# A change to a kernel

A Trainium2 kernel in raw Bass. Each change is traced through the code before it is run; then its result is given, and at the end why.

## The inputs

From the reference program:

~~~python
kernel_name = 'mk_sandwich_d1_jaxref_r8_dc7ed8'
~~~

The reference program's inputs, by name, type and shape:

~~~text
L0_attn_x: float32 [16, 256, 128]
L0_attn_Wq: float32 [8, 128, 16]
L0_attn_bq: float32 [8, 16]
L0_attn_Wk: float32 [8, 128, 16]
L0_attn_bk: float32 [8, 16]
L0_attn_Wv: float32 [8, 128, 16]
L0_attn_bv: float32 [8, 16]
L0_attn_Wc2q: float32 [8, 16, 8]
L0_attn_bc2q: float32 [8, 8]
L0_attn_Wo: float32 [128, 128]
L0_attn_bo: float32 [128]
L0_attn_g1: float32 [128]
L0_attn_beta1: float32 [128]
L0_attn_g2: float32 [128]
L0_attn_beta2: float32 [128]
L0_attn_W1: float32 [128, 512]
L0_attn_b1: float32 [512]
L0_attn_Wm: float32 [512, 8]
L0_attn_bm: float32 [8]
L0_attn_Wqo: float32 [8, 512]
L0_attn_bqo: float32 [512]
L0_attn_W2: float32 [512, 128]
L0_attn_b2: float32 [128]
L0_ffn_gate_w: float32 [128, 8]
L0_ffn_w1: float32 [8, 128, 512]
L0_ffn_b1: float32 [8, 512]
L0_ffn_w2: float32 [8, 512, 128]
L0_ffn_b2: float32 [8, 128]
~~~

## The kernel

This version passes the check below. Parts that the changes do not touch are left out, as marked.

~~~python
import itertools
from contextlib import ExitStack
import concourse.bass as bass
from concourse import mybir
F32 = mybir.dt.float32
BF16 = mybir.dt.bfloat16
FP16 = mybir.dt.float16
I32 = mybir.dt.int32
ALU = mybir.AluOpType
ACT = mybir.ActivationFunctionType
AX_X = mybir.AxisListType.X
AX_XY = mybir.AxisListType.XY
P = 128
PI = 3.141592653589793
LN_EPS = 1e-05
# ... lines 16 to 25 left out
):
    NB, S, C = x_d.shape
# ... lines 28 to 30 left out
    NE, _, EF = ew1.shape
    assert C == P and H * HD == P and S == 2 * P and FF == 4 * P and EF == 4 * P
    TPB = S // P
    NT = NB * TPB
    GT = 4
    NG = NT // GT
    NH = 2
    GH = NG // NH
    TH = NT // NH
# ... lines 40 to 42 left out
    EC = EF // P
# ... lines 44 to 49 left out
    TS = 256
    RS = TS // P
    XS = (NT * P - NE) // TS
    NS = XS + NE
    RB = NT * P // TS + 1
    NBLK = RB * NE // 2 + 1
    ROW = C + 5
    assert UW == 1024 and H * NQ * 2 == P
    ctx = ExitStack()
    with ctx:
        def sb(name, shape, dt=F32):
            return ctx.enter_context(nc.sbuf_tensor(name, shape, dt))
        def sem(name):
            return ctx.enter_context(nc.semaphore(name))
        ps = ctx.enter_context(nc.psum_tensor("ps", [P, 8, 512], F32))
# ... lines 65 to 68 left out
        arena = sb("arena", [P, 13 * 512])
# ... lines 70 to 72 left out
        srow = projf[:, 0:NT * ROW].rearrange("p (t n) -> p t n", t=NT)
# ... lines 74 to 90 left out
        def setup(*dims):
# ... lines 92 to 96 left out
            assert s_off[0] <= 8 * UW
# ... lines 98 to 102 left out
        def last_batches(*dims):
# ... lines 104 to 108 left out
            assert l_off[0] <= 15 * S
# ... lines 110 to 116 left out
        rt = arena[:, 0:6 * NT * NE].rearrange("p (a t e) -> p a t e", a=6, t=NT)
        q_off = [6 * NT * NE]
        def late(n):
            v = arena[:, q_off[0]:q_off[0] + n]
# ... lines 121 to 128 left out
        assert q_off[0] <= 13 * 512
        mv_all = sb("mv_all", [P, 2, NT])
        zrow = sb("zrow", [P, ROW])
        u_bias = sb("u_bias", [P, P])
        n2 = sb("n2", [P, NT, 2 * H])
        inv = sb("inv", [P, NT, 2 * H])
        late_s = sb("late_s", [P, 2496])
        qm = late_s[:, 0:8 * TH * NQ].rearrange("p (h k t n) -> p h k t n", h=NH, k=4, t=TH)
        tl = late_s[:, 1024:1024 + 20 * NT].rearrange("p (k t) -> p k t", k=20)
        ex = late_s[:, 1664:1664 + NT * NX].rearrange("p (t n) -> p t n", t=NT)
        lx = late_s[:, 1984:1984 + 2 * NT * NE].rearrange("p (k t e) -> p k t e", k=2, t=NT)
        wuv, b_row, b_perm = (late_s[:, 256 * i:256 * i + 256].rearrange("p (a n) -> p a n", a=2) for i in range(3))
        b_row, b_perm = b_row[0:1], b_perm[0:1]
        vb = sb("vb", [P, NT, H * VW + 16])
# ... lines 143 to 150 left out
        ident = sb("ident", [P, P])
# ... lines 152 to 160 left out
        xs_d = nc.dram_tensor("sorted_rows", [NBLK * TS, ROW], F32).ap()
# ... lines 162 to 176 left out
        d2 = sb("d2", [P, NT])
        mean_at = sb("mean_at", [P, GH, 32])
        std0 = sb("std0", [P, NT])
        xnT = sb("xnT", [P, NT * P])
        stats = sb("stats", [P, GT, 6])
        mv = sb("mv", [P, GT, 2])
        mhalf = sb("mhalf", [P, NT])
# ... lines 184 to 199 left out
        tok_id = sb("tok_id", [P, NT])
        rs = sb("rs", [P, 8, NT])
        sl_i = sb("sl_i", [P, NT], I32)
# ... lines 203 to 209 stand in the diff
        qk32 = [early(F32, 2, S) for i in range(2)]
        qk_rest = early(F32, 2, S)
        parts = [early(BF16, 6, S) for i in range(2)]
# ... lines 213 to 217 left out
        m_d = nc.dram_tensor("m_parts", [2, H, S], BF16).ap()
        hsum = sb("hsum", [P, TPB, H])
        small = sb("small", [P, 8])
# ... lines 221 to 241 stand in the diff
        NLIST = FULL + 1
        fidx_f = sb("fidx_f", [P, DEPTH, RS])
        fidx = sb("fidx", [P, DEPTH, RS], I32)
        fst = sb("fst", [P, 2, RS, 10])
        tile_list = sb("tile_list", [P, 2])
        ar_b = arena[:, :].bitcast(BF16)
# ... lines 248 to 255 left out
        xn_ready, xnT_ps, xnT_ready, uv_ps, u_out, v_out = (sem("p_" + n) for n in "xn xnT_ps xnT uv_ps u_out v_out".split())
        qk_ps, qk_out, qk_split = (sem("a_" + n) for n in "qk_ps qk_out qk_split".split())
        u_split = sem("a_u_split")
        m_split, m_put, m_in, turn_ps, turn_out = (sem("a_" + n) for n in "m_split m_put m_in turn_ps turn_out".split())
        qk_put, u_put, qk_in, u_in = ([sem(f"a_{n}{i}") for i in range(k)] for n, k in
                                                   (("qk_put", 2), ("u_put", 2), ("qk_in", 3), ("u_in", 2)))
        stacks_set, wuv_ready, qkw_ready, flag_mins = (sem("a_" + n) for n in "stacks_set wuv qkw flag_mins".split())
# ... lines 263 to 267 left out
        dve_own = sem("dve_own")
        pool_own = sem("pool_own")
        bd_loaded = sem("bd_loaded")
        post_loaded = sem("post_loaded")
# ... lines 272 to 292 left out
        step = {n: sem("c_" + n) for n in (
            "zero at_ps aT y_ps y xg ysq p1 acc acT va ra qe q8 tanh ang cos sa qe_ps qeT z_ps zsq t tsq "
            "tred tx dot vb rb vc rc s1 x2c vd rd xr ids").split()}
# ... lines 296 to 305 stand in the diff
        g_mask = sem("g_mask")
        g_ps = sem("g_ps")
        g_min = sem("g_min")
# ... lines 309 to 316 left out
        def rows(g, lo, hi):
            return srow[:, g * GT:(g + 1) * GT, lo:hi]
        def t_of(g):
            return u_sb[:, g * GT:(g + 1) * GT, :]
        def over_c(v):
            return v.unsqueeze(2).to_broadcast([P, GT, C])
# ... lines 323 to 330 left out
        PARTS = [slice(0, 2 * GT), slice(2 * GT, NT)]
# ... lines 332 to 334 left out
        def y_of(g):
            if g == NG - 1:
                return gb[:, 1, :, :].rearrange("p t n -> p (t n)")
            return projf[:, NT * ROW + g * GT * P:NT * ROW + (g + 1) * GT * P]
# ... lines 339 to 385 left out
        def either(eng, body):
            eng.wait_ge(flag_ready, 1)
            v = eng.value_load(flag[0:1, 0:1], min_val=0, max_val=1)
# ... lines 389 to 393 left out
        def _(sp):
# ... lines 395 to 407 left out
            sp.dma_start(wm_sb[:, :, :], Wm.rearrange("(c p) n -> p c n", p=P)).then_inc(post_loaded, 16)
            sp.dma_start(b1c[:, :], b1.rearrange("(c p) -> p c", p=P), allow_slow_non_contiguous=True).then_inc(post_loaded, 16)
            sp.dma_start(bm_row[:, :], bm.rearrange("(a n) -> a n", a=1)).then_inc(post_loaded, 16)
            sp.dma_start(b2_row[:, :], b2.rearrange("(a n) -> a n", a=1)).then_inc(post_loaded, 16)
            sp.dma_start(wo_sb[:, :], Wo).then_inc(post_loaded, 16)
            for i, v in enumerate((bo, g1, beta1, g2, beta2)):
                sp.dma_start(vec_bc[:, i, :], v.partition_broadcast(P)).then_inc(post_loaded, 16)
            sp.dma_start(gw_sb[:, :], gate_w).then_inc(post_loaded, 16)
            for v, o in ((beta2, vecs[:, NE:NE + 1]), (bo, vecs[:, NE + 1:NE + 2]), (g1, cols[:, 0:1]), (g2, cols[:, 1:2]),
# ... lines 417 to 423 stand in the diff
                sp.dma_start(wqo9[NQ:NQ + 1, :], bqo.rearrange("(a n) -> a n", a=1)).then_inc(post_loaded, 16)
                sp.dma_start(w2_sb[:, :, :], W2.rearrange("(c p) n -> p c n", p=P)).then_inc(post_loaded, 16)
            def put_qk(b):
# ... lines 427 to 468 left out
            def zeros(n):
                lo = z_at[0]
                z_at[0] += n
                sp.dma_start(zv[:, lo:lo + n, :], zrow[:, :].unsqueeze(1).to_broadcast([P, n, ROW])).then_inc(z_stored, 16)
# ... lines 473 to 501 left out
            batches(sp, body, False)
            left = NBLK * RS - z_at[0]
            for i in range(4):
# ... lines 505 to 516 stand in the diff
                j = s % DEPTH
                e = sp.value_load(exp_i[0:1, 0, s:s + 1], min_val=0, max_val=NE - 1)
                sp.wait_ge(fs["y_ps"], s - DEPTH + 1)
                sp.dma_start(fw1[j], ew1[bass.ds(e, 1)].rearrange("e c f -> (e c) f")).then_inc(f_w[j], 16)
                sp.dma_start(fw2[j], ew2[bass.ds(e, 1)].rearrange("e (c p) n -> p (e c) n", p=P)).then_inc(f_w[j], 16)
            sp.wait_ge(step["x2c"], GH)
# ... lines 523 to 531 stand in the diff
        def _(pool):
            nc.gpsimd.memset(bdiag[:, :], 0.0).then_inc(zeros_ready, 1)
            nc.gpsimd.memset(ident[:, :], 0.0).then_inc(consts_ready, 1)
            nc.gpsimd.memset(ident_b[:, :], 0.0).then_inc(consts_ready, 1)
            nc.gpsimd.memset(ident_h[:, :], 0.0).then_inc(consts_ready, 1)
            pool.wait_ge(consts_ready, 3)
            for m in (ident, ident_b, ident_h):
# ... lines 539 to 590 left out
            def split_u(b):
# ... lines 592 to 598 left out
                by = inv[:, b * TPB:(b + 1) * TPB, :].rearrange("p t (a h) -> p (t a) h", a=2).unsqueeze(2).to_broadcast([P, 2 * TPB, NQ, H])
# ... lines 600 to 627 left out
            pool_rstd(7)
            split_qk(1)
            root_out(0)
# ... lines 631 to 637 stand in the diff
                pool.wait_ge(unit_free, by_dve[last_of("max", b)])
                if b:
                    pool.wait_ge(turn_ps, turn_no["m", b - 1] + 1)
                m = mxs[:, b % 2, :, :]
                nc.gpsimd.tensor_copy(mtok[:, :, 0, :], m).then_inc(m_split, 1)
# ... lines 643 to 649 stand in the diff
                nc.gpsimd.tensor_copy(b1c_bc[:, :, :], b1c[:, :].unsqueeze(2).to_broadcast([P, FC, P])).then_inc(consts_ready, 1)
                nc.gpsimd.memset(wqoT[:, :, :], 0.0).then_inc(consts_ready, 1)
                nc.gpsimd.tensor_copy(be1_cols[:, :], cols[:, 2:3].to_broadcast([P, P])).then_inc(consts_ready, 1)
                nc.gpsimd.tensor_scalar(CE[:, 0:C], ident[:, :], -1.0 / C, None, ALU.add).then_inc(consts_ready, 1)
# ... lines 654 to 659 left out
            def body(b, par, first, last, slow):
# ... lines 661 to 667 left out
                nc.gpsimd.tensor_tensor(xb, xb, mv_all[:, 0, b * TPB:(b + 1) * TPB].unsqueeze(2).to_broadcast([P, TPB, C]), ALU.subtract)
# ... lines 669 to 680 left out
            nc.gpsimd.tensor_copy(srow[:, :, C + 1], tok_id[:, :]).then_inc(step["ids"], 1)
            for to, pattern, base in ((side, [[0, NE // 2], [-2, 2]], 1),
                                      (row_from, [[RB * TS, NE // 2], [RB * TS - 1, 2]], 0),
# ... lines 684 to 703 left out
            def scatter(k, lo=None, hi=None):
                if lo is None:
                    lo, hi = (NK + RS * (k - 1), NK + RS * k)
                for t in range(lo, hi):
                    if t % TH == 0:
                        pool.wait_ge(rsem["i"], t // TH + 1)
                        pool.wait_ge(step["xr"], t // TH + 1)
                    if t % GT == 0:
                        pool.wait_ge(step["x2c"], t // GT + 1)
                    nc.gpsimd.indirect_dma_start(xs_d, bass.IndirectOffsetOnAxis(ap=sl_i[:, t:t + 1], axis=0),
                                                 srow[:, t, 0:ROW], None).then_inc(scat[k], 16)
            out2 = out.rearrange("b s c -> (b s) c")
            def f_rstd(s):
                pool.wait_ge(fs["var"], s + 1)
                nc.gpsimd.tensor_tensor(fst[:, s % 2, :, 9], fst[:, s % 2, :, 8], mhalf[:, 0:RS], ALU.pow).then_inc(fs["r"], 1)
            def f_store(s):
                j = s % DEPTH
                pool.wait_ge(fs["idx"], s + 1)
                pool.wait_ge(fs["res"], s + 1)
                for t in range(RS):
                    nc.gpsimd.indirect_dma_start(out2, bass.IndirectOffsetOnAxis(ap=fidx[:, j, t:t + 1], axis=0),
                                                 fres[j][:, t, :], None, bounds_check=NT * P - 1,
# ... lines 726 to 730 left out
            for s in range(NS):
# ... lines 732 to 734 left out
            f_store(NS - 1)
        @block.scalar
        def _(act):
# ... lines 738 to 751 left out
            def x_norm(g):
# ... lines 753 to 755 left out
                for i in range(GT):
                    t = g * GT + i
                    v = nc.scalar.activation(xn[g % 2][:, i, :], x_all[:, t, :], ACT.Identity, bias=d2[:, t:t + 1], scale=mv_all[:, 1, t:t + 1])
# ... lines 759 to 855 left out
            def turn(g):
                act.wait_ge(step["at_ps"], g + 1)
                if g >= 2:
                    act.wait_ge(step["y_ps"], g - 1)
# ... lines 860 to 873 left out
            def cos(h):
                act.wait_ge(step["ang"], h + 1)
                nc.scalar.activation(qm[:, h, 3, :, :], qm[:, h, 1, :, :], ACT.Sin, bias=halfpi[:, 0:1], scale=-2 * PI).then_inc(step["cos"], 1)
# ... lines 877 to 904 left out
            def dot_x(g):
# ... lines 906 to 910 left out
                for i in range(GT):
                    t = g * GT + i
                    dx = nc.scalar.activation(ysq[1][:, i * P:(i + 1) * P], tx[g % 2][:, i * P:(i + 1) * P], ACT.Identity,
                                              accum_out=tl[:, 17, t:t + 1])
                dx.then_inc(step["dot"], 1)
            def exps(h):
                act.wait_ge(rsem["e"], h + 1)
                d = rt[:, 1, h * TH:(h + 1) * TH, :]
                nc.scalar.activation(d, d, ACT.Exp).then_inc(rsem["s"], 1)
# ... lines 920 to 927 left out
            for g in range(NG):
                if g == NG - 1:
                    tanh(0)
                square_y(g)
                if g + 2 < NG:
# ... lines 933 to 976 left out
            dot_x(6)
            dot_x(7)
            half_root(6, 7, step["vd"], step["rd"], 1)
# ... lines 980 to 987 stand in the diff
                    xr = nc.scalar.activation(fxr[s % 2][:, t, :], frow[j][:, t, 0:C], ACT.Identity, bias=frow[j][:, t, C + 4:C + 5],
                                              scale=frow[j][:, t, C + 2:C + 3])
                xr.then_inc(fs["xr"], 1)
# ... lines 991 to 1012 stand in the diff
                act.dma_start(fw2[s], ew2[bass.ds(e, 1)].rearrange("e (c p) n -> p (e c) n", p=P)).then_inc(f_w[s], 16)
            nc.scalar.activation(hT[:, 5:6], mhalf[:, 0:1], ACT.Gelu)
            act.wait_ge(step["x2c"], GH + 1)
            act.wait_ge(rsem["x"], 3)
# ... lines 1017 to 1022 left out
            f_xT(1)
            first_weights(3)
            f_gelu(0)
            first_weights(4)
# ... lines 1027 to 1033 stand in the diff
                if s + 2 < NS:
# ... lines 1035 to 1041 stand in the diff
            pe.sem_inc(h_tr, 1)
            def turn_x(g):
                pe.wait_ge(xn_ready, g + 1)
                if g >= 2:
                    pe.wait_ge(xnT_ready, g - 1)
                for i in range(GT):
                    mm = nc.tensor.transpose(ps[:, 6 + g % 2, i * P:(i + 1) * P], xn[g % 2][:, i, :], ident[:, :])
# ... lines 1049 to 1090 left out
            def unit(kind, b1, n):
                k = unit_no[kind, b1, n]
                if k >= 3:
# ... lines 1094 to 1100 stand in the diff
                    nc.tensor.matmul(o[:, 336:336 + NQ], b1c_bc[:, i, :], wm_sb[:, i, :], start=(i == 0), stop=False)
                nc.tensor.matmul(o[:, 336:336 + NQ], one[:, :], bm_row[:, :], start=False, stop=True)
                for i in range(2):
                    nc.tensor.transpose(o[:, i * P:(i + 1) * P], w1_sb[:, i * P:(i + 1) * P], ident[:, :])
                for i in range(FC):
                    nc.tensor.transpose(o[:, 256 + i * 16:256 + i * 16 + NQ + 1], wqo9[:, i * P:(i + 1) * P], ident[0:NQ + 1, 0:NQ + 1])
                nc.tensor.matmul(o[:, 320:321], wo_sb[:, :], bv_col[:, :], start=True, stop=True).then_inc(unit_ready, 1)
            def weights_2():
                o = unit(*weights_unit(2))
                weights_taken(pe, 1)
                for i in range(2, FC):
                    nc.tensor.transpose(o[:, (i - 2) * P:(i - 1) * P], w1_sb[:, i * P:(i + 1) * P], ident[:, :])
# ... lines 1113 to 1133 left out
            for i in range(2):
                mm = nc.tensor.transpose(ps[:, 4, i * P:(i + 1) * P], wraw[:, i, :], ident[:, :])
# ... lines 1136 to 1153 left out
            for g in range(NG):
# ... lines 1155 to 1157 left out
                if g + 2 < NG:
# ... lines 1159 to 1170 left out
            for i in range(2):
                mm = nc.tensor.matmul(ps[0:1, 7, i * P:(i + 1) * P], small[:, 4 + i:5 + i], ident[:, :], start=True, stop=True)
            mm.then_inc(flag_all, 1)
            pe.wait_ge(v_out, NG)
            max_unit(0, 1)
            max_unit(0, 2)
            def body(b, par, first, last, slow):
# ... lines 1178 to 1194 left out
                def norm_rows():
                    pe.wait_ge(g_src, b + 1)
                    pe.wait_ge(turn_out, turns_before[b])
                    for s in range(2):
                        for tt in range(TPB):
                            c = s * S + tt * P
                            mm = nc.tensor.transpose(tbank[0:H, c:c + P], g_norm[:, tt, s * H:(s + 1) * H], ident[:, :])
# ... lines 1202 to 1310 left out
            def turn_gates(h):
                pe.wait_ge(step["xg"], 4 * h + 2)
                for i in range(GT):
                    mm = nc.tensor.transpose(ps[:, 2 + h, i * 64:(i + 1) * 64], gx_s[:, i * P:(i + 1) * P], ident[0:64, 0:64])
# ... lines 1315 to 1317 left out
            def turn(g):
                if g:
                    pe.wait_ge(step["aT"], g)
                for i in range(GT):
                    mm = nc.tensor.transpose(ps[:, 0, i * P:(i + 1) * P], u_sb[:, g * GT + i, :], ident[:, :])
                mm.then_inc(step["at_ps"], 1)
            def out_proj(g):
# ... lines 1325 to 1327 left out
                nc.tensor.matmul(ps[:, 1, :], wo_c[:, :], aT[g % 2], start=True, stop=True).then_inc(step["y_ps"], 1)
# ... lines 1329 to 1336 left out
            def turn_acc(h):
                pe.wait_ge(step["acc"], h + 1)
                for i in range(GT):
                    mm = nc.tensor.transpose(ps[:, 2 + h, i * 64:(i + 1) * 64], acc_s[:, i * P:(i + 1) * P], ident[0:64, 0:64])
                mm.then_inc(step["acT"], 1)
            def turn_qe(g):
# ... lines 1343 to 1347 left out
                nc.tensor.transpose(ps[:, g % 2, 0:P], flat[:, c:c + P], ident[:, :]).then_inc(step["qe_ps"], 1)
# ... lines 1349 to 1358 left out
            for g in range(NG + 1):
                if g + 1 < NG:
                    turn(g + 1)
                if g < NG:
# ... lines 1363 to 1369 left out
            def count_rows(h):
                pe.wait_ge(rsem["p"], 2 * h + 1)
                m = rt[:, 0, h * TH:(h + 1) * TH, :].rearrange("p t e -> p (t e)")
                nc.tensor.matmul(ps[:, 2 + h, 0:TH * NE], ones[:, :], m, start=True, stop=True)
                nc.tensor.matmul(ps[:, 2 + h, TH * NE:2 * TH * NE], tri_m[:, :], m, start=True, stop=True).then_inc(rsem["p"], 1)
# ... lines 1375 to 1392 left out
            for g in range(GH, NG - 1):
                gate_x(g)
            gate_x(NG - 1).then_inc(step["xg"], 1)
# ... lines 1396 to 1404 left out
            def list_out():
                pe.wait_ge(rsem["x"], 1)
                for k in range(2):
                    mm = nc.tensor.matmul(ps[0:1, 5, k * P:(k + 1) * P], tile_list[:, k:k + 1], ident[:, :], start=True, stop=True)
                mm.then_inc(rsem["x"], 1)
            def f_in(s):
                pe.wait_ge(fs["xr"], s + 1)
                if s:
                    pe.wait_ge(fs["xT"], s)
                for t in range(RS):
                    mm = nc.tensor.transpose(ps[:, 0, t * P:(t + 1) * P], fxr[s % 2][:, t, :], ident[:, :])
                mm.then_inc(fs["xT_ps"], 1)
            def f_up(s):
                par = s % 2
                pe.wait_ge(f_w[s % DEPTH], 32 * (s // DEPTH + 1))
                pe.wait_ge(fs["xT"], s + 1)
                for c in range(EC):
                    mm = nc.tensor.matmul(ps[:, 1 + 2 * par + c // 2, (c % 2) * TS:(c % 2 + 1) * TS],
                                          fw1[s % DEPTH][:, c * P:(c + 1) * P], fxT[par], start=True, stop=True)
                    if c % 2 == 1:
# ... lines 1425 to 1441 stand in the diff
            f_up(0)
            f_in(1)
# ... lines 1444 to 1455 stand in the diff
            def chain(ins):
                own_steps[0] += 1
                ins.then_inc(dve_own, 1)
                dve.wait_ge(dve_own, own_steps[0])
            dve.sem_inc(h_done, 1)
            nc.vector.memset(zrow[:, :], 0.0).then_inc(zfill, 1)
            def ln_stats(g):
                if g % 2 == 0:
                    dve.wait_ge(x_loaded[g // 2], 16)
                for i in range(GT):
                    bs = nc.vector.bn_stats(stats[:, i, :], x_all[:, g * GT + i, :])
# ... lines 1467 to 1475 left out
                nc.vector.tensor_scalar(mv_all[:, 1, g * GT:(g + 1) * GT], mv[:, :, 1], LN_EPS, None, ALU.add).then_inc(st_var, 1)
# ... lines 1477 to 1491 left out
            def take_u(g):
                dve.wait_ge(uv_ps, g + 1)
                nc.vector.tensor_tensor(u_sb[:, g * GT:(g + 1) * GT, :], slot[1 + g % 2].rearrange("p (t a n) -> p t a n", t=GT, a=2)[:, :, 0, :],
                                        u_bias[:, :].unsqueeze(1).to_broadcast([P, GT, P]), ALU.add).then_inc(u_out, 1)
# ... lines 1496 to 1502 left out
            def reciprocals(hh):
                r = inv[:, PARTS[hh], :]
                dve.wait_ge(nrm_half, hh + 1)
                nc.vector.reciprocal(r, r).then_inc(inv_rec, 1)
            def take_weights_1():
# ... lines 1508 to 1512 left out
                nc.vector.tensor_copy(wqoT.rearrange("p c (r n) -> p c r n", n=32)[:, :, :, 0:NQ + 1],
                                      o[:, 256:256 + FC * 16].rearrange("p (c n) -> p c n", n=16)[:, :, 0:NQ + 1].unsqueeze(2).to_broadcast(
                                          [P, FC, 4, NQ + 1])).then_inc(unit_free, 1)
            def take_weights_2():
# ... lines 1517 to 1523 left out
                nc.vector.tensor_copy(be2_cols[:, :], vecs_c[:, NE:NE + 1].to_broadcast([P, P])).then_inc(w_dve, 1)
            def take_weights_3():
# ... lines 1526 to 1529 left out
                nc.vector.tensor_scalar(bg_bc[:, NE:NE + 1], o[:, 320 + NE:321 + NE], 1.0 / C, LN_EPS, ALU.mult, ALU.add)
                nc.vector.tensor_copy(wA[:, :], o[:, 272:272 + NQ])
                nc.vector.tensor_copy(wBT[:, :], o[:, 0:P]).then_inc(unit_free, 1)
            def take_weights_4():
# ... lines 1534 to 1537 left out
                nc.vector.tensor_copy(side[:, :], o[:, 256:256 + NQ])
                for i in range(GT):
                    r = slice(32 * i, 32 * i + NQ + 1)
# ... lines 1541 to 1547 stand in the diff
                chain(nc.vector.tensor_scalar(mean_w[:, :], mean_w[:, :], 1.0 / C, None, ALU.mult))
                nc.vector.tensor_scalar(wo_c[:, :], wo_sb[:, :], mean_w[:, 0:1], None, ALU.subtract)
                nc.vector.tensor_scalar(be2c_bc[:, :], be2_bc, mean_w[:, 1:2], None, ALU.subtract)
# ... lines 1551 to 1556 left out
            for i in range(2):
                cp = nc.vector.tensor_copy(bcol_bc[:, i, :], bcol[:, i:i + 1].to_broadcast([P, P]))
# ... lines 1559 to 1576 left out
            for g in range(NG):
                if g + 2 < NG and g + 2 not in by_scalar:
                    x_norm(g + 2)
                if g + 4 < NG:
# ... lines 1581 to 1590 left out
            norm_out(NG - 1)
# ... lines 1592 to 1610 left out
            def body(b, par, first, last, slow):
# ... lines 1612 to 1629 left out
                def mask(n):
                    for h in range(2):
                        mk = nc.vector.tensor_scalar(g_qrow[:, h * S:(h + 1) * S], g_row[:, 0:S],
                                                     ident[0:H, u_head(2 * n + h):u_head(2 * n + h) + 1], None, ALU.mult)
# ... lines 1634 to 1644 left out
                def heads(b1):
                    v = hbank.rearrange("p (t h n) -> p t h n", t=TPB, h=H)
                    dve.wait_ge(h_tr, b1 + 2)
                    nc.vector.reciprocal(hsum[:, :, :], v[:, :, :, HD]).then_inc(h_rec, 1)
                    dve.wait_ge(h_rec, b1 + 1)
                    o = u_sb[:, b1 * TPB:(b1 + 1) * TPB, :].rearrange("p t (h d) -> p t h d", h=H)
                    nc.vector.tensor_tensor(o, v[:, :, :, 0:HD], hsum[:, :, :].unsqueeze(3).to_broadcast([P, TPB, H, HD]),
# ... lines 1652 to 1685 left out
            def first_sum(g):
                dve.wait_ge(step["y_ps"], g + 1)
                nc.vector.scalar_tensor_tensor(y_of(g), ps[:, 1, :], vecs_c[:, NE + 1:NE + 2], xnT[:, g * GT * P:(g + 1) * GT * P],
                                               ALU.add, ALU.add).then_inc(step["y"], 1)
            def var_y(h):
                dve.wait_ge(step["acT"], h + 1)
                nc.vector.tensor_scalar(T(0, h).rearrange("p (g i) -> p g i", i=GT), turned(h, 32, 1)[:, :, :, 0], LN_EPS, None, ALU.add).then_inc(step["va"], 1)
            def angle(h):
# ... lines 1694 to 1697 left out
                nc.vector.tensor_tensor(q, q, bA_bc[:, :].unsqueeze(1).to_broadcast([P, TH, NQ]), ALU.add).then_inc(step["q8"], 1)
# ... lines 1699 to 1712 left out
            def weigh(g):
                dve.wait_ge(step["zsq"], 2 * g + 2)
                z = zview(g, 0, ZW)
                nc.vector.tensor_tensor(t_of(g).rearrange("p (b t) c -> p b t c", b=2), z[:, :, :, 0:C],
                                        g2_bc.unsqueeze(1).unsqueeze(1).to_broadcast([P, 2, 2, C]), ALU.mult)
                nc.vector.tensor_copy(ex[:, g * GT:(g + 1) * GT, :].rearrange("p (b t) n -> p b t n", b=2), z[:, :, :, C:ZW]).then_inc(step["t"], 2)
            def var_z(h):
                dve.wait_ge(step["zsq"], NG * (h + 1))
                nc.vector.scalar_tensor_tensor(T(2, h), T(0, h), LN_EPS, T(8, h), ALU.mult, ALU.add).then_inc(step["vb"], 1)
            def var_o(h):
                mt, st = (ex[:, h * TH:(h + 1) * TH, i] for i in range(2))
                dve.wait_ge(step["t"], NG * (h + 1))
# ... lines 1725 to 1730 left out
                chain(nc.vector.tensor_tensor(T(15, h), T(14, h), st, ALU.add))
# ... lines 1732 to 1734 left out
            def gate_o(h):
                gt = ex[:, h * TH:(h + 1) * TH, 2:NX]
                lw = lx[:, 1, h * TH:(h + 1) * TH, :]
                chain(nc.vector.tensor_tensor(lw, gt, T(3, h).unsqueeze(2).to_broadcast([P, TH, NE]), ALU.mult))
                chain(nc.vector.tensor_tensor(lw, lw, bg_bc[:, 0:NE].unsqueeze(1).to_broadcast([P, TH, NE]), ALU.add))
            def newton(var, to, done, h):
                dve.wait_ge(done, 2 * h + 1)
                chain(nc.vector.reciprocal(T(to, h), T(to, h)))
                chain(nc.vector.tensor_tensor(T(13, h), T(to, h), T(to, h), ALU.mult))
                chain(nc.vector.scalar_tensor_tensor(T(13, h), T(13, h), -0.5, T(var, h), ALU.mult, ALU.mult))
                nc.vector.scalar_tensor_tensor(T(to, h), T(13, h), 1.5, T(to, h), ALU.add, ALU.mult).then_inc(done, 1)
            def logits(h):
# ... lines 1747 to 1749 left out
                chain(nc.vector.tensor_tensor(lw, lw, T(5, h).unsqueeze(2).to_broadcast([P, TH, NE]), ALU.mult))
# ... lines 1751 to 1757 left out
            def add_x(g):
                dve.wait_ge(step["s1"], g + 1)
                dve.wait_ge(step["rc"], 2 * (g // GH) + 2)
                for i in range(GT):
                    t = g * GT + i
                    x2 = nc.vector.scalar_tensor_tensor(srow[:, t, 0:C], u_sb[:, t, :], tl[:, 5, t:t + 1], x_all[:, t, :], ALU.mult, ALU.add)
                x2.then_inc(step["x2c"], 1)
# ... lines 1765 to 1779 left out
            def dots(h):
# ... lines 1781 to 1786 left out
                chain(nc.vector.tensor_scalar(T(12, h), T(4, h), -LN_EPS, None, ALU.add))
# ... lines 1788 to 1794 left out
            def best(h):
                lo, d, pick = lx[:, 0, h * TH:(h + 1) * TH, :], rt[:, 1, h * TH:(h + 1) * TH, :], rt[:, 2, h * TH:(h + 1) * TH, :]
                top, first = (rs[:, i, h * TH:(h + 1) * TH] for i in range(2))
                over_e = lambda v: v.unsqueeze(2).to_broadcast([P, TH, NE])
                over_t = lambda v: v.unsqueeze(1).to_broadcast([P, TH, NE])
                chain(nc.vector.tensor_reduce(top, lo, AX_X, ALU.max))
                nc.vector.tensor_tensor(d, lo, over_e(top), ALU.subtract)
                chain(nc.vector.tensor_tensor(pick, lo, over_e(top), ALU.is_equal))
                chain(nc.vector.tensor_tensor(pick, pick, over_t(pref[:, :]), ALU.mult))
                chain(nc.vector.tensor_reduce(first, pick, AX_X, ALU.max))
                chain(nc.vector.tensor_tensor(pick, pick, over_e(first), ALU.is_equal))
                nc.vector.tensor_tensor(rt[:, 0, h * TH:(h + 1) * TH, :], pick, over_t(side[:, :]), ALU.mult).then_inc(rsem["p"], 1)
# ... lines 1807 to 1810 left out
            def places(h):
# ... lines 1812 to 1814 left out
                dve.wait_ge(rsem["p"], 2 * h + 2)
# ... lines 1816 to 1823 left out
                chain(nc.vector.tensor_reduce(rs[:, 6, h * TH:(h + 1) * TH], at, AX_X, ALU.add))
                nc.vector.tensor_copy(sl_i[:, h * TH:(h + 1) * TH], rs[:, 6, h * TH:(h + 1) * TH]).then_inc(rsem["i"], 1)
            def weight_in(h):
                d = rt[:, 1, h * TH:(h + 1) * TH, :]
                dve.wait_ge(step["rd"], 2 * h + 2)
                nc.vector.tensor_tensor(d, d, T(7, h).unsqueeze(2).to_broadcast([P, TH, NE]), ALU.mult).then_inc(rsem["e"], 1)
                nc.vector.tensor_copy(srow[:, h * TH:(h + 1) * TH, C + 2], T(7, h))
                nc.vector.scalar_tensor_tensor(srow[:, h * TH:(h + 1) * TH, C + 4], T(7, h), -1.0, T(10, h), ALU.mult, ALU.mult)
                nc.vector.tensor_tensor(srow[:, h * TH:(h + 1) * TH, C + 3], mv_all[:, 0, h * TH:(h + 1) * TH], T(10, h), ALU.subtract)
# ... lines 1833 to 1839 stand in the diff
                std_gi = std0[:, h * TH:(h + 1) * TH].rearrange("p (g i) -> p g i", i=GT)
                nc.vector.tensor_tensor(d2[:, h * TH:(h + 1) * TH].rearrange("p (g i) -> p g i", i=GT), gates_x[:, :, :, NE], std_gi, ALU.mult)
                chain(nc.vector.tensor_tensor(lx[:, 0, h * TH:(h + 1) * TH, :].rearrange("p (g i) e -> p g i e", i=GT), gates_x[:, :, :, 0:NE],
                                              std_gi.unsqueeze(3).to_broadcast([P, GH, GT, NE]), ALU.mult))
# ... lines 1844 to 1847 left out
            def list_tiles():
                full, made, end, beg, here, val = cut_list(0, NLIST + 1), cut_list(1, NLIST), cut_list(2, NLIST), cut_list(3, NLIST), cut_list(4, NLIST), cut_list(5, 2 * NLIST)
                flat_of = lambda v: v.rearrange("p k e -> p (k e)")
                over_k = lambda v, n=NLIST: v.unsqueeze(1).to_broadcast([P, n, NE])
                upto = flat(4, 1).rearrange("p (e t) -> p t e", t=TH)[:, RS - 1:TH:RS, :]
# ... lines 1853 to 1856 left out
                chain(nc.vector.tensor_scalar(full[:, 1:FULL + 1, :], made[:, 0:FULL, :], -(TS - 1) / 2.0, 1.0 / TS, ALU.add, ALU.mult))
                chain(nc.vector.tensor_scalar(full[:, 1:FULL + 1, :], full[:, 1:FULL + 1, :], MAGIC, None, ALU.add))
                chain(nc.vector.tensor_scalar(full[:, 1:FULL + 1, :], full[:, 1:FULL + 1, :], -MAGIC, None, ALU.add))
                chain(nc.vector.scalar_tensor_tensor(full[:, FULL + 1, :], full[:, FULL, :], -1.0 * TS, made[:, FULL - 1, :], ALU.mult, ALU.add))
# ... lines 1861 to 1871 left out
                nc.vector.tensor_reduce(tile_list[:, :], flat_of(val).rearrange("p (a n) -> p a n", a=2), AX_X, ALU.add).then_inc(rsem["x"], 1)
                dve.wait_ge(rsem["x"], 2)
                nc.vector.tensor_copy(exp_i[0:1, 0, :], ps[0:1, 5, 0:NS])
                nc.vector.tensor_scalar(exp_i[0:1, 1, :], ps[0:1, 5, P:P + NS], NBLK - 1.0, None, ALU.add).then_inc(rsem["x"], 1)
            chain(nc.vector.reciprocal(std0[:, :], mv_all[:, 1, :]))
# ... lines 1877 to 1949 left out
            list_tiles()
            for g in range(GH + 1, NG):
                add_shift(g)
# ... lines 1953 to 1991 stand in the diff
                    f_finish(s - 1)
            f_finish(NS - 1)
_INS = ['L0_attn_x', 'L0_attn_Wq', 'L0_attn_bq', 'L0_attn_Wk', 'L0_attn_bk', 'L0_attn_Wv', 'L0_attn_bv',
# ... lines 1995 to 2017 left out
~~~

## The check

Each version is built for the chip and then run in the instruction-level simulator with its race detector on. The run must end, and the outputs must be finite and agree with the reference within bounds. A version can fail by a data race, a semaphore race, a deadlock, NaN or inf, wrong values, a read of memory that it has not written, or a refusal by the build. The simulator fills memory that was never written with NaN and refuses most reads of bytes that still belong to an earlier tile.

## Change 1, to the kernel above

~~~diff
--- before.py
+++ after.py
@@ -203,7 +203,6 @@
         exp_i = sb("exp_i", [1, 2, NS], I32)
         slot_no = sb("slot_no", [P, 1])
         eb1_sb = sb("eb1_sb", [P, NE, EC])
-        eb2_sb = sb("eb2_sb", [P, NE])
         mxs = sb("mxs", [P, 2, TPB, H])
         mtok = sb("mtok", [P, TPB, 2, H], BF16)
         mrow = sb("mrow", [2 * H, S], BF16)
@@ -221,21 +220,22 @@
         flag = sb("flag", [P, 1], I32)
         ZA = NBLK * RS // (2 * NB)
         DEPTH = 6
+        RDEPTH = 8
         def cut_up(flat, off, n, shape, depth):
             bufs = [flat[:, off + i * n:off + (i + 1) * n] for i in range(depth)]
             return bufs if shape is None else [v.rearrange("p (a n) -> p a n", a=shape) for v in bufs]
         xf = x_all[:, :, :].rearrange("p t c -> p (t c)")
         fw1 = cut_up(bigf, 0, EF, None, DEPTH)
         fw2 = cut_up(bigf, DEPTH * EF, EC * C, EC, DEPTH)
-        frow = cut_up(xf, 0, RS * ROW, RS, DEPTH)
+        frow = cut_up(xf, 0, RS * ROW, RS, DEPTH) + cut_up(xf, DEPTH * RS * ROW + 2 * RS * C, RS * ROW, RS, RDEPTH - DEPTH)
         a0 = 6 * NT * NE
         fg = cut_up(arena, a0, EC * TS, EC, 2)
         fxT = cut_up(arena, a0 + 2 * EC * TS, TS, None, 2)
+        eb2_bc = xf[:, 2640:2640 + NE * C].rearrange("p (e c) -> p e c", e=NE)
         fxr = cut_up(xf, DEPTH * RS * ROW, RS * C, RS, 2)
-        fyT = cut_up(arena, a0 + 2 * (EC + 1) * TS, TS, None, 2)
-        fwy = cut_up(arena, a0 + 2 * (EC + 2) * TS, RS * C, RS, 2)
-        fres = cut_up(arena, a0 + 2 * (EC + 3) * TS, RS * C, RS, DEPTH)
-        assert a0 + (2 * EC + 6 + DEPTH) * TS <= 13 * 512
+        fz = cut_up(arena, a0 + 2 * (EC + 1) * TS, RS * C, RS, 2)
+        fres = cut_up(arena, a0 + 2 * (EC + 2) * TS, RS * C, RS, DEPTH)
+        assert a0 + (2 * EC + 4 + DEPTH) * TS <= 13 * 512
         NK = TH
         FULL = (NT - NK) // RS + 1
         assert (NK + RS * (FULL - 1)) * P > NE * (TS - 1) + TS * (FULL - 1)
@@ -296,10 +296,11 @@
         rsem = {n: sem("r_" + n) for n in "p e x i s".split()}
         scat = [sem(f"scat{k}") for k in range(FULL)]
         f_w = [sem(f"f_w{i}") for i in range(DEPTH)]
-        f_rows = [sem(f"f_rows{i}") for i in range(DEPTH)]
+        f_rows = [sem(f"f_rows{i}") for i in range(RDEPTH)]
         f_out = [sem(f"f_out{i}") for i in range(DEPTH)]
         fs = {n: sem("f_" + n) for n in (
-            "xr xT_ps xT h_ps g y_ps yT y_tr wy var r idx res").split()}
+            "xr xT_ps xT h_ps g y_ps z var r idx res").split()}
+        eb2_in = sem("eb2_in")
         g_src = sem("g_src")
         g_tr = sem("g_tr")
         g_rows = sem("g_rows")
@@ -417,7 +418,6 @@
                          (beta1, cols[:, 2:3])):
                 sp.dma_start(o, v.rearrange("(c a) -> c a", a=1)).then_inc(post_loaded, 16)
             sp.dma_start(eb1_sb[:, :, :], eb1.rearrange("e (c p) -> p e c", p=P), allow_slow_non_contiguous=True).then_inc(post_loaded, 16)
-            sp.dma_start(eb2_sb[:, :], eb2.rearrange("e p -> p e"), allow_slow_non_contiguous=True).then_inc(post_loaded, 16)
             def late_weights():
                 sp.dma_start(w1_sb[:, :], W1).then_inc(post_loaded, 16)
                 sp.dma_start(wqo9[0:NQ, :], Wqo).then_inc(post_loaded, 16)
@@ -505,12 +505,12 @@
                 zeros(left * (i + 1) // 4 - left * i // 4)
             sp.wait_ge(h_done, NB + 1)
             def rows_in(s):
-                j = s % DEPTH
+                j = s % RDEPTH
                 blk = sp.value_load(exp_i[0:1, 1, s:s + 1], min_val=0, max_val=NBLK - 1)
                 if s < FULL:
                     sp.wait_ge(scat[s], 16 * (RS if s else NK))
-                if s >= DEPTH:
-                    sp.wait_ge(fs["res"], s - DEPTH + 1)
+                if s >= RDEPTH:
+                    sp.wait_ge(fs["res"], s - RDEPTH + 1)
                 sp.dma_start(frow[j], xs_d.rearrange("(s t p) n -> s p t n", p=P, t=RS)[bass.ds(blk, 1)].rearrange(
                     "s p t n -> p (s t) n")).then_inc(f_rows[j], 16)
             def weights_in(s):
@@ -523,9 +523,14 @@
             sp.wait_ge(rsem["x"], 3)
             for s in range(DEPTH):
                 rows_in(s)
+            sp.wait_ge(step["x2c"], NG)
+            sp.dma_start(eb2_bc[:, :, :].rearrange("p e c -> p (e c)"), eb2.rearrange("e c -> (e c)").partition_broadcast(P)).then_inc(eb2_in, 16)
+            for s in range(DEPTH, RDEPTH):
+                rows_in(s)
             for s in range(DEPTH, NS):
                 weights_in(s)
-                rows_in(s)
+                if s + RDEPTH - DEPTH < NS:
+                    rows_in(s + RDEPTH - DEPTH)
             for j in range(DEPTH):
                 sp.wait_ge(f_out[j], 16 * RS * len(range(j, NS, DEPTH)))
         @block.gpsimd
@@ -631,7 +636,7 @@
             split_u(0)
             split_u(1)
             split_qk(2)
-            pool.wait_ge(post_loaded, 16 * 18)
+            pool.wait_ge(post_loaded, 16 * 17)
             for g in range(GH):
                 nc.gpsimd.tensor_copy(gw_at[:, g, 16 * g:16 * g + NE + 1], vecs[:, 0:NE + 1]).then_inc(consts_ready, 1)
             def split_max(b):
@@ -643,7 +648,7 @@
                 pool.wait_ge(m_split, 2 * b + 1)
                 nc.gpsimd.tensor_tensor(mtok[:, :, 1, :], m, mtok[:, :, 0, :], ALU.subtract).then_inc(m_split, 1)
             def spread_weights():
-                pool.wait_ge(post_loaded, 16 * 22)
+                pool.wait_ge(post_loaded, 16 * 21)
                 for i in range(2):
                     pool.wait_ge(qk_put[(NB - 2 + i) % 2], 16 * NB // 2)
                 pool.wait_ge(turn_ps, turn_no["u", NB - 1] + 1)
@@ -980,8 +985,8 @@
             nc.scalar.activation(hT[:, 4:5], mhalf[:, 0:1], ACT.Exp)
             exps(1)
             def f_xr(s):
-                j = s % DEPTH
-                act.wait_ge(f_rows[j], 16 * (s // DEPTH + 1))
+                j = s % RDEPTH
+                act.wait_ge(f_rows[j], 16 * (s // RDEPTH + 1))
                 if s >= 2:
                     act.wait_ge(fs["xT_ps"], s - 1)
                 for t in range(RS):
@@ -991,22 +996,15 @@
             def f_xT(s):
                 act.wait_ge(fs["xT_ps"], s + 1)
                 nc.scalar.copy(fxT[s % 2], ps[:, 0, 0:TS]).then_inc(fs["xT"], 1)
-            def expert_bias(table, s):
-                e = act.value_load(exp_i[0:1, 0, s:s + 1], min_val=0, max_val=NE - 1)
-                return table[:, bass.ds(e, 1), :].rearrange("p e c -> p (e c)")
             def f_gelu(s):
                 par = s % 2
-                bias = expert_bias(eb1_sb, s)
+                e = act.value_load(exp_i[0:1, 0, s:s + 1], min_val=0, max_val=NE - 1)
+                bias = eb1_sb[:, bass.ds(e, 1), :].rearrange("p e c -> p (e c)")
                 for c in range(EC):
                     if c % 2 == 0:
                         act.wait_ge(fs["h_ps"], s * (EC // 2) + c // 2 + 1)
                     nc.scalar.activation(fg[par][:, c, :], ps[:, 1 + 2 * par + c // 2, (c % 2) * TS:(c % 2 + 1) * TS], ACT.Gelu,
                                          bias=bias[:, c:c + 1]).then_inc(fs["g"], 1)
-            def f_yT(s):
-                par = s % 2
-                bias = expert_bias(eb2_sb[:, :].unsqueeze(2), s)
-                act.wait_ge(fs["y_ps"], s + 1)
-                nc.scalar.activation(fyT[par], ps[:, 5 + 2 * par, 0:TS], ACT.Identity, bias=bias).then_inc(fs["yT"], 1)
             def first_weights(s):
                 e = act.value_load(exp_i[0:1, 0, s:s + 1], min_val=0, max_val=NE - 1)
                 act.dma_start(fw1[s], ew1[bass.ds(e, 1)].rearrange("e c f -> (e c) f")).then_inc(f_w[s], 16)
@@ -1027,7 +1025,6 @@
             f_xr(2)
             f_xT(2)
             f_xr(3)
-            f_yT(0)
             first_weights(5)
             for s in range(1, NS):
                 f_gelu(s)
@@ -1035,7 +1032,6 @@
                     f_xT(s + 2)
                 if s + 3 < NS:
                     f_xr(s + 3)
-                f_yT(s)
         @block.tensor
         def _(pe):
             pe.sem_inc(pv_done, 1)
@@ -1094,7 +1090,7 @@
                     slot_free(pe, k)
                 return slot[k % 3]
             def weights_1():
-                pe.wait_ge(post_loaded, 16 * 22)
+                pe.wait_ge(post_loaded, 16 * 21)
                 pe.wait_ge(consts_ready, 31)
                 o = unit(*weights_unit(1))
                 for i in range(FC):
@@ -1425,17 +1421,14 @@
                         mm.then_inc(fs["h_ps"], 1)
             def f_down(s):
                 par = s % 2
+                if s >= 2:
+                    pe.wait_ge(fs["z"], s - 1)
                 for c in range(EC):
                     pe.wait_ge(fs["g"], s * EC + c + 1)
-                    mm = nc.tensor.matmul(ps[:, 5 + 2 * par, 0:TS], fw2[s % DEPTH][:, c, :], fg[par][:, c, :], start=(c == 0), stop=(c == EC - 1))
+                    for t in range(RS):
+                        mm = nc.tensor.matmul(ps[:, 5 + t, par * C:(par + 1) * C], fg[par][:, c, t * P:(t + 1) * P], fw2[s % DEPTH][:, c, :],
+                                              start=(c == 0), stop=(c == EC - 1))
                 mm.then_inc(fs["y_ps"], 1)
-            def f_back(s):
-                pe.wait_ge(fs["yT"], s + 1)
-                if s:
-                    pe.wait_ge(fs["wy"], s)
-                for t in range(RS):
-                    mm = nc.tensor.transpose(ps[:, 6, t * P:(t + 1) * P], fyT[s % 2][:, t * P:(t + 1) * P], ident[:, :])
-                mm.then_inc(fs["y_tr"], 1)
             list_out()
             pe.wait_ge(rsem["x"], 3)
             f_in(0)
@@ -1444,12 +1437,9 @@
             for s in range(NS):
                 if s + 1 < NS:
                     f_up(s + 1)
-                if s:
-                    f_back(s - 1)
                 if s + 2 < NS:
                     f_in(s + 2)
                 f_down(s)
-            f_back(NS - 1)
         @block.vector
         def _(dve):
             own_steps = [0]
@@ -1541,7 +1531,7 @@
                     mb = nc.vector.tensor_copy(MB[r, i, :], o[r, 0:ZW])
                 mb.then_inc(unit_free, 1)
             def prepare_means():
-                dve.wait_ge(post_loaded, 16 * 22)
+                dve.wait_ge(post_loaded, 16 * 21)
                 nc.vector.tensor_tensor(b2_row[:, :], b2_row[:, :], be1_bc[0:1, :], ALU.add)
                 nc.vector.tensor_reduce(mean_w[:, 0:1], wo_sb[:, :], AX_X, ALU.add)
                 chain(nc.vector.tensor_reduce(mean_w[:, 1:2], be2_bc, AX_X, ALU.add))
@@ -1833,7 +1823,8 @@
             def weight_out(h):
                 dve.wait_ge(rsem["s"], h + 1)
                 chain(nc.vector.tensor_reduce(rs[:, 0, h * TH:(h + 1) * TH], rt[:, 1, h * TH:(h + 1) * TH, :], AX_X, ALU.add))
-                nc.vector.reciprocal(srow[:, h * TH:(h + 1) * TH, C], rs[:, 0, h * TH:(h + 1) * TH]).then_inc(step["xr"], 1)
+                total = rs[:, 0, h * TH:(h + 1) * TH]
+                nc.vector.scalar_tensor_tensor(srow[:, h * TH:(h + 1) * TH, C], total, LN_EPS, total, ALU.mult, ALU.mult).then_inc(step["xr"], 1)
             def gates(h):
                 dve.wait_ge(step["xg"], 4 * h + 3)
                 gates_x = ps[:, 2 + h, 0:GT * 64].rearrange("p (i g e) -> p g i e", i=GT, e=16)
@@ -1953,39 +1944,40 @@
                 add_x(g)
             def f_weigh(s):
                 par, j = s % 2, s % DEPTH
-                dve.wait_ge(fs["y_tr"], s + 1)
+                e = dve.value_load(exp_i[0:1, 0, s:s + 1], min_val=0, max_val=NE - 1)
                 if s >= 2:
                     dve.wait_ge(fs["res"], s - 1)
-                for t in range(RS):
-                    wy = nc.vector.tensor_scalar(fwy[par][:, t, :], ps[:, 6, t * P:(t + 1) * P], frow[j][:, t, C:C + 1],
-                                                 None, ALU.mult)
-                wy.then_inc(fs["wy"], 1)
+                dve.wait_ge(fs["y_ps"], s + 1)
+                nc.vector.tensor_tensor(fz[par], ps[:, 5:5 + RS, par * C:(par + 1) * C], eb2_bc[:, bass.ds(e, 1), :].to_broadcast([P, RS, C]),
+                                        ALU.add).then_inc(fs["z"], 1)
                 if s >= DEPTH:
                     dve.wait_ge(f_out[j], 16 * RS * (s // DEPTH))
-                nc.vector.tensor_scalar(fidx_f[:, j, :], frow[j][:, :, C + 1], 0.0, 2.0 * NT * P, ALU.is_equal, ALU.mult).then_inc(dve_own, 1)
-                dve.wait_ge(fs["wy"], s + 1)
+                nc.vector.tensor_scalar(fidx_f[:, j, :], frow[s % RDEPTH][:, :, C + 1], 0.0, 2.0 * NT * P, ALU.is_equal, ALU.mult).then_inc(dve_own, 1)
+                dve.wait_ge(fs["z"], s + 1)
                 for t in range(RS):
-                    st = nc.vector.bn_stats(fst[:, par, t, 0:6], fwy[par][:, t, :])
+                    st = nc.vector.bn_stats(fst[:, par, t, 0:6], fz[par][:, t, :])
                 st.then_inc(dve_own, 1)
                 own_steps[0] += 2
                 dve.wait_ge(dve_own, own_steps[0] - 1)
-                nc.vector.scalar_tensor_tensor(fidx[:, j, :], fidx_f[:, j, :], -1.0, frow[j][:, :, C + 1], ALU.add, ALU.add).then_inc(fs["idx"], 1)
+                nc.vector.scalar_tensor_tensor(fidx[:, j, :], fidx_f[:, j, :], -1.0, frow[s % RDEPTH][:, :, C + 1], ALU.add, ALU.add).then_inc(fs["idx"], 1)
                 dve.wait_ge(dve_own, own_steps[0])
                 for t in range(RS):
                     ag = nc.vector.bn_aggr(fst[:, par, t, 6:8], fst[:, par, t, 0:6])
                 chain(ag)
-                nc.vector.tensor_scalar(fst[:, par, :, 8], fst[:, par, :, 7], LN_EPS, None, ALU.add).then_inc(fs["var"], 1)
+                nc.vector.scalar_tensor_tensor(fst[:, par, :, 8], frow[s % RDEPTH][:, :, C], LN_EPS, fst[:, par, :, 7], ALU.max, ALU.add).then_inc(fs["var"], 1)
             def f_finish(s):
                 par, j = s % 2, s % DEPTH
                 dve.wait_ge(fs["r"], s + 1)
                 for t in range(RS):
-                    nr = nc.vector.tensor_scalar(fwy[par][:, t, :], fwy[par][:, t, :], fst[:, par, t, 6:7], fst[:, par, t, 9:10],
+                    nr = nc.vector.tensor_scalar(fz[par][:, t, :], fz[par][:, t, :], fst[:, par, t, 6:7], fst[:, par, t, 9:10],
                                                  ALU.subtract, ALU.mult)
                 chain(nr)
                 for t in range(RS):
-                    add = nc.vector.scalar_tensor_tensor(fres[j][:, t, :], frow[j][:, t, 0:C], frow[j][:, t, C + 3:C + 4], fwy[par][:, t, :],
+                    add = nc.vector.scalar_tensor_tensor(fres[j][:, t, :], frow[s % RDEPTH][:, t, 0:C], frow[s % RDEPTH][:, t, C + 3:C + 4], fz[par][:, t, :],
                                                          ALU.add, ALU.add)
                 add.then_inc(fs["res"], 1)
+            dve.wait_ge(rsem["x"], 3)
+            dve.wait_ge(eb2_in, 16)
             for s in range(NS):
                 f_weigh(s)
                 if s:
~~~

### Trace

1. Hunks in order.
- `eb2_sb` is removed.
- `RDEPTH = 8` is added. `frow` gains two slots in `xf`. `eb2_bc` is a new view of `xf`. `fyT` and `fwy` become `fz`, and `fres` moves down in `arena`.
- `f_rows` has 8 semaphores. `yT`, `y_tr` and `wy` are replaced by `z`. `eb2_in` is new.
- One `post_loaded` DMA goes.
- `rows_in` indexes by `RDEPTH`.
- The SP tail waits for `x2c >= NG`, loads `eb2_bc` and runs `rows_in` two ahead.
- The `post_loaded` waits go 18→17 and 22→21 (four places).
- `f_xr` uses `RDEPTH`. `f_yT` and its calls are removed.
- `f_down` swaps operands, writes `ps[:, 5 + t, par * C:(par + 1) * C]` and waits on `z`. `f_back` is removed.
- `srow[..., C]` now holds `LN_EPS * total * total`.
- `f_weigh` reads `ps[:, 5:5 + RS, ...]`, adds `eb2_bc` and writes `fz`. `f_finish` uses `fz`. Two waits precede the DVE loop.

2. Sizes. `TPB = 2`, `RS = 2`, `ROW = 133`, `EC = 4`. `tl` spans `1024:1024 + 20 * NT` and `ex` starts at 1664, so NT = 32, NG = 8, GH = 4, TH = 16. `lx` spans `1984 + 2 * NT * NE` within 2496, which gives NE = 8 if it fills the tile. Then XS = (4096 − 8) // 256 = 15 and NS = 23.

3. Layout of `xf`, in floats.
- `frow[0..5]`: 0..1596.
- `fxr`: 1596..2108.
- `frow[6..7]`: 2108..2640.
- `eb2_bc`: 2640..3664.
The ranges are disjoint and lie inside NT·C = 4096. In `arena`, a0 = 1536. `fg` ends at 3584, `fxT` at 4096, `fz` at 4608 and `fres` at 6144, below 6656. The assert holds.

4. Do the new `xf` regions overwrite live `x_all`? Offsets 2108..3664 are tiles 16 to 28, in the second half. `add_x(g)` reads `x_all[:, t, :]` and ends with `x2.then_inc(step["x2c"], 1)`. `sp.wait_ge(step["x2c"], NG)` stands before the `eb2_bc` DMA, `rows_in(6)` and `rows_in(7)`, so all eight groups have finished reading. Other readers of `x_all` after that point are not printed. The first read of `eb2_bc` follows `dve.wait_ge(eb2_in, 16)`, and `eb2_in` has one DMA.

5. `post_loaded` count. The printed list gives 5 + 5 + 1 + 5 + 1 = 17 DMAs after the removal, assuming five pairs in the column loop. `late_weights` prints four more, which makes 21. Both constants are full totals and agree.

6. Row slots. `rows_in(8)` reuses slot 0 after `res >= 1`. `rows_in(22)` uses slot 6 after `res >= 15`, the finish of s = 14. `f_xr(8)` waits `f_rows[0] >= 32`, and `f_xr(22)` waits `f_rows[6] >= 48`, met by s = 6, 14 and 22. The SP loop issues `weights_in(6)`, `rows_in(8)`, and so on up to `weights_in(20)`, `rows_in(22)`. After that 23 < 23 fails, so every s is loaded once. For a cycle: `weights_in(7)` sits behind `res >= 1`, which of the `f_down` calls needs only `f_down(0)` and `f_down(1)`, through `f_weigh(1)`, with weights from `first_weights`. No wait points forward.

7. Removed waits.
- `f_yT` carried `act.wait_ge(fs["y_ps"], s + 1)`. `f_gelu(s + 2)` rewrites `fg[par]`, which `f_down(s)` reads. It waits on `h_ps` from `f_up(s + 2)`, issued on PE after `f_down(s)`. The Trainium skill, "TensorE: Matmul & The Clock Gate", states that matmuls start and end in program order, so that read is over.
- `f_back` carried `wy >= s`, which guarded bank 6 as a whole. Its replacement is `pe.wait_ge(fs["z"], s - 1)`, examined in step 9.

8. Matmul legality and accumulation. The stationary operand `fg[par][:, c, t * P:(t + 1) * P]` is 128×128 and the moving operand `fw2[...][:, c, :]` is 128×128. The output is 128 fp32 columns in one bank. t = 0 goes to bank 5 and t = 1 to bank 6, so the two open groups are in different banks. The start of s + 1 clears bits only, after group s has stopped, and the data of the other parity stays. The DVE add has one PSUM input.

9. Banks 5 and 6 across engines. Before the change parity chose the bank, `5 + 2 * par`, so PE wrote bank 7 while ACT read bank 5. Now both parities share banks 5 and 6 and differ only in columns, 0:128 and 128:256.
- s = 0: `f_down(0)` writes columns 0:128 of banks 5 and 6, then `y_ps` = 1.
- DVE `f_weigh(0)` passes `dve.wait_ge(fs["y_ps"], 1)` and reads `ps[:, 5:7, 0:128]` on all 128 partitions.
- PE continues with `f_up(2)`, `f_in(3)` and `f_down(1)`. For s = 1, `if s >= 2` is false, so the only waits are on `fs["g"]`.
Does any of those waits imply `z >= 1`? `f_up(2)` waits on `f_w[2]` and `xT >= 3`. `f_in(3)` waits on `xr >= 4`. `g` comes from `f_gelu(1)`, which waits on `h_ps`. These come from ACT, PE and DMAs. `rows_in(3)` waits on `scat[3]`, whose scatter needs `x2c` and `xr` counts that DVE posts before its `f_weigh` loop. None depends on `f_weigh(0)`. DVE may still be in `add_x` or waiting on `eb2_in` while PE runs ahead.
- Middle, s = 11: `f_down(11)` waits `z >= 10`, which is the read of s = 9. The read of s = 10 is not covered. An indirect path through `rows_in` gives only `res >= s - 4` or so, which is older still.
- Last, s = 22: the wait is `z >= 21`, and the read of s = 21 stays open.
So on every trip the PE write of `f_down(s)` and the DVE read of `f_weigh(s - 1)` touch the same bank and the same quadrants with nothing between them. The Trainium skill, "PSUM — Partial Sum Buffer", states that two engines on one bank and quadrant collide even at disjoint columns, and that the guard goes by bank, not by address. This is raw Bass, and no printed line supplies that guard. The wait on `z` protects only the same columns two trips back.

10. Arithmetic. The old value was LN(w·z) with w = 1/total, which equals (z − mean)/sqrt(var + eps·total²). The new `fst[..., 8]` is max(row[C], eps) + var with row[C] = eps·total². `total` sums exponentials whose largest term is 1, given a positive scale, so the max leaves real rows unchanged and gives zero-filled rows eps. The values agree.

11. Remaining places. `fz[par]` is rewritten after `res >= s - 1`, and `bn_stats` follows `dve.wait_ge(fs["z"], s + 1)`. `dve.value_load(exp_i...)` follows `rsem["x"] >= 3`. `fz` and `fres` occupy `arena` bytes that `fyT`, `fwy` and `fres` held. The earlier users of those bytes are left out. Whether a register-offset broadcast operand on DVE builds, the Trainium skill does not say.

12. Weighing. Space, counts, slot reuse and arithmetic close on printed lines, and no deadlock appears. The one open fault is the unordered PE write and DVE read on banks 5 and 6. It is missing an order on every schedule, starting with `f_down(1)` against `f_weigh(0)`. The forecast is a data race reported as a PSUM bank conflict.

Verdict before the run: it fails with a data race (chance of passing: 14 in 100).

### Result

The version failed with a data race.

~~~text
PsumBankConflict: PSUM bank conflict (core 0): DVE READ(ps) and the earlier PE WRITE(ps) both use PSUM bank 5, partitions 0-31, and nothing orders them: the earlier instruction is PE instruction #1762 and engine DVE is only synchronized with PE instructions through #1755.
Prior Instruction I-9216 :  PE Matmult wait:S[f_g]>=5 out=[dt.float32@ps_set+2688:[[4096, 128], [1, 128]]] in=[dt.float32@big_set+3584:[[8192, 128], [1, 128]], dt.float32@arena_set+2560:[[6656, 128], [1, 128]]] start_tensor_calc=True stop_tensor_calc=False tile_size=(128, 128) tile_position=(0, 0) 
Current Instruction I-11872 : DVE TensorTensor out=[dt.float32@arena_set+4096:[[6656, 128], [1, 256]]] in=[dt.float32@ps_set+2560:[[4096, 128], [512, 2], [1, 128]], dt.float32@x_all_set:R[DVE_tmp_11879][[4096, 128], [0, 2], [1, 128]]] op=AluOpType.add  update:S[f_z]++1
~~~

## Trying a fix

Step 9 found this. PE #1762 is the first matmul of `f_down(1)` (`f_g>=5`, `ps_set+2688`); the DVE read at 2560 is `f_weigh(0)`, ordered only through #1755. A repair needs one bank per parity: `5 + 2 * par`, with `t` outermost so its two groups never overlap.

~~~diff
--- before.py
+++ after.py
@@ -1424,8 +1424,9 @@
                 if s >= 2:
                     pe.wait_ge(fs["z"], s - 1)
-                for c in range(EC):
-                    pe.wait_ge(fs["g"], s * EC + c + 1)
-                    for t in range(RS):
-                        mm = nc.tensor.matmul(ps[:, 5 + t, par * C:(par + 1) * C], fg[par][:, c, t * P:(t + 1) * P], fw2[s % DEPTH][:, c, :],
+                for t in range(RS):
+                    for c in range(EC):
+                        if t == 0:
+                            pe.wait_ge(fs["g"], s * EC + c + 1)
+                        mm = nc.tensor.matmul(ps[:, 5 + 2 * par, t * C:(t + 1) * C], fg[par][:, c, t * P:(t + 1) * P], fw2[s % DEPTH][:, c, :],
                                               start=(c == 0), stop=(c == EC - 1))
                 mm.then_inc(fs["y_ps"], 1)
@@ -1949,5 +1950,6 @@
                     dve.wait_ge(fs["res"], s - 1)
                 dve.wait_ge(fs["y_ps"], s + 1)
-                nc.vector.tensor_tensor(fz[par], ps[:, 5:5 + RS, par * C:(par + 1) * C], eb2_bc[:, bass.ds(e, 1), :].to_broadcast([P, RS, C]),
+                nc.vector.tensor_tensor(fz[par], ps[:, 5 + 2 * par, 0:RS * C].rearrange("p (t c) -> p t c", t=RS),
+                                        eb2_bc[:, bass.ds(e, 1), :].to_broadcast([P, RS, C]),
                                         ALU.add).then_inc(fs["z"], 1)
                 if s >= DEPTH:
~~~

`f_down(s)` and the read of s − 1 now use different banks, and `z >= s - 1` covers the last read of the same bank. The second group's start clears bits only, after the first group has stopped, so both results stay readable. Counts and space are unchanged. The remaining risk is a fault hidden behind this first DVE read, in the row slots inside `xf` or in the left-out readers of `x_all`; it looks modest. Chance of passing: 85 in 100.

The patched version passed the check.

The run confirms that one bank per parity, with `t` outermost, removes the conflict and that no hidden fault stops the check; it was not run on a chip. The patch cures the fault. One bank per parity is not the only repair, as the text before the run has it: `pe.wait_ge(fs["z"], s)` ahead of `f_down(s)` would also order the pair, but it was not tried. The patch keeps the two-trip slack of `z >= s - 1`, but gives up an overlap: the `t = 1` matmuls, once spread between the `g` waits, now follow the last one. The two hunks were tested only together.

## Why change 1 failed

By the rule that step 9 cites, two engines on one bank and quadrant collide even at disjoint columns. In the first kernel `5 + 2 * par` put neighbouring trips in different banks, and `wy >= s` guarded bank 6. The reader of banks 5 and 7 was ACT, which ran `f_yT(s - 1)` before `f_gelu(s)`, so the waits on `g` in `f_down(s)` also came after that read. The change moved the read to DVE, which posts nothing to `g`, and put both parities in banks 5 and 6.

On a chip an overlap raises the collision error and can corrupt the read (not run).

The trace in hindsight. Step 9 decided it, naming the pair that the run reported. One number there is off: "`res >= s - 4` or so" is `res >= s - 5`, since `f_down(11)` follows `f_in(13)` and `rows_in(13)` waits for 13 − 8 + 1 = 6. Its clause that PE wrote bank 7 while ACT read bank 5 is false too: `f_down(1)` waits for `g >= 5` from `f_gelu(1)`, and ACT runs `f_yT(0)` before that. Neither error touches the verdict.

Step 2 made NE = 8 depend on `lx` filling its tile; arena offset 2560 = 1536 + 1024 confirms it. Steps 4 and 11 left open the unprinted users of `x_all` and `arena`. The patched version keeps those lines, the register-offset `eb2_bc` operand and the step 10 arithmetic, so they build and pass in the simulator.

To carry over. When a raw Bass change moves PSUM buffers between banks, or hands their read to another engine, list the banks and quadrants that each engine touches in neighbouring trips. Check that every two accesses by different engines that share a bank and a quadrant are ordered, by a direct wait or by a chain of waits through other semaphores, even where their columns differ.
